# A change to a kernel

A Trainium2 kernel in raw Bass. Each change is traced through the code before it is run; then its result is given, and at the end why.

## The inputs

From the reference program:

~~~python
kernel_name = 'mk_adj_resnorm_d2_adj_r2_86e014'
~~~

The reference program's inputs, by name, type and shape:

~~~text
x: float32 [16, 512, 256]
adj: int32 [16, 512, 512]
L0_gnn_attn_w: float32 [3, 512]
L0_gnn_attn_b: float32 [3]
L0_gnn_W1: float32 [3, 256, 1024]
L0_gnn_b1: float32 [3, 1024]
L0_gnn_W2: float32 [3, 1024, 256]
L0_gnn_b2: float32 [3, 256]
L0_gnn_g1: float32 [3, 256]
L0_gnn_beta1: float32 [3, 256]
L0_gnn_g2: float32 [3, 256]
L0_gnn_beta2: float32 [3, 256]
L1_gnn_W: float32 [256, 256]
L1_gnn_a: float32 [512, 1]
~~~

## The kernel

This version passes the check below.

~~~python
import concourse.bass as bass
from concourse import mybir
from contextlib import ExitStack
B, N, D, F = 16, 512, 256, 1024
FFN_LAYERS = 3
LAST = FFN_LAYERS
LAYERS = FFN_LAYERS + 1
P = 128
NT = N // P
DT = D // P
FT = F // P
EPS = 1e-5
SLOPE = 0.2
MASKED = 9e15
TOP = 16
STREAMS = LAYERS
ORDER = (2, 1, 0, 3)
ROUNDS = B + LAYERS - 1
SLOTS = ROUNDS * LAYERS
BODY = STREAMS * LAYERS
FIRST_STEP = -3
LOOP_FIRST = (LAYERS - 1) * LAYERS + 1
LOOP_COUNT = (SLOTS - LAYERS * (LAYERS - 1) - 3 - LOOP_FIRST) // BODY
def slot(j):
    if not 0 <= j < SLOTS:
        return None
    layer = ORDER[j % LAYERS]
    b = j // LAYERS - layer
    return (layer, b) if 0 <= b < B else None
def is_ffn(j):
    return slot(j) is not None and slot(j)[0] < FFN_LAYERS
def is_last(j):
    return slot(j) is not None and slot(j)[0] == LAST
def is_skip(j):
    return slot(j) is not None and slot(j)[0] == FFN_LAYERS - 1
def is_first(j):
    return slot(j) is not None and slot(j)[0] == 0
def is_any(j):
    return slot(j) is not None
def before(kind, j):
    return sum(1 for m in range(max(0, min(j, SLOTS))) if kind(m))
class Step:
    def __init__(self, k, turn=None):
        self.k, self.turn = k, turn
    def count(self, kind, j, per, extra=0):
        c = per * before(kind, j) + extra
        if self.turn is None:
            return c
        return self.turn * (per * (before(kind, LOOP_FIRST + BODY) - before(kind, LOOP_FIRST))) + c
    def batch(self, j):
        b = slot(j)[1]
        return b if self.turn is None else self.turn * STREAMS + b
def run_steps(engine, step):
    for k in range(FIRST_STEP, LOOP_FIRST):
        step(Step(k))
    with engine.Fori(0, LOOP_COUNT) as turn:
        for k in range(LOOP_FIRST, LOOP_FIRST + BODY):
            step(Step(k, turn))
    for k in range(LOOP_FIRST + LOOP_COUNT * BODY, SLOTS + 1):
        step(Step(k))
def gnn_kernel(nc, x, adj, attn_w, attn_b, W1, b1, W2, b2, g1, beta1, g2, beta2, W, a, out):
    f32, f32r, bf16, i32 = (mybir.dt.float32, mybir.dt.float32r, mybir.dt.bfloat16, mybir.dt.int32)
    ALU = mybir.AluOpType
    ACT = mybir.ActivationFunctionType
    x_v = x.rearrange("b (t p) d -> b p t d", p=P)
    out_v = out.rearrange("b (t p) d -> b p t d", p=P)
    adj_v = adj.rearrange("b (t p) j -> b t p j", p=P)
    ctx = ExitStack()
    with ctx:
        def sb(name, shape, dt=f32):
            return ctx.enter_context(nc.sbuf_tensor(name, shape, dt))
        def bank(name):
            return ctx.enter_context(nc.psum_tensor(name, [P, 512], f32))
        def sem(name):
            return ctx.enter_context(nc.semaphore(name))
        w1h = sb("w1h", [P, FFN_LAYERS, DT, F], f32r)
        w1l = sb("w1l", [P, FFN_LAYERS, DT, F], f32r)
        w2h = sb("w2h", [P, FFN_LAYERS, FT, D], f32r)
        w2l = sb("w2l", [P, FFN_LAYERS, FT, D], f32r)
        wg = sb("wg", [P, DT, D])
        attn_b_w = sb("attn_b_w", [P, FFN_LAYERS, 2, D])
        a_b = sb("a_b", [P, 2, D])
        b2_b = sb("b2_b", [P, FFN_LAYERS, D])
        g1_b = sb("g1_b", [P, FFN_LAYERS, D])
        beta1_b = sb("beta1_b", [P, FFN_LAYERS, D])
        g2_b = sb("g2_b", [P, FFN_LAYERS, D])
        beta2_b = sb("beta2_b", [P, FFN_LAYERS, D])
        attn_bias = sb("attn_bias", [P, FFN_LAYERS])
        b1_col = sb("b1_col", [P, FFN_LAYERS * FT])
        ident = sb("ident", [P, P])
        minus_half = sb("minus_half", [P, NT])
        waited = sb("waited", [P, NT])
        feat = [sb(f"feat{q}", [P, NT, D]) for q in range(STREAMS)]
        mask = [sb(f"mask{q}", [P, NT, N], bf16) for q in range(STREAMS)]
        adj_in = sb("adj_in", [P, N // 2], i32)
        x_again = sb("x_again", [P, NT, D])
        wh = sb("wh", [P, NT, D])
        prob = [sb(f"prob{i}", [P, NT, N]) for i in range(2)]
        small = sb("small", [P, N])
        relu = sb("relu", [P, N])
        hid = [sb(f"hid{i}", [P, NT, D]) for i in range(2)]
        hTh = sb("hTh", [P, DT, N], f32r)
        hTl = sb("hTl", [P, DT, N], f32r)
        gh = sb("gh", [P, 2, N], f32r)
        gl = sb("gl", [P, 2, N], f32r)
        dot = sb("dot", [P, 2, 2, NT])
        source = sb("source", [P, 2, NT])
        carrier = sb("carrier", [P, NT])
        low = sb("low", [P, 2, NT])
        den = sb("den", [P, 2, NT])
        rden = sb("rden", [P, NT])
        top = sb("top", [P, 2, TOP])
        stats = {n: sb(f"stats_{n}", [P, NT, 6]) for n in ("att", "fin", "ffn", "skip")}
        mom = {n: sb(f"mom_{n}", [P, NT, 2]) for n in ("att", "fin", "ffn", "skip")}
        veps = {n: sb(f"veps_{n}", [P, NT]) for n in ("att", "fin", "ffn", "skip")}
        rstd = {n: sb(f"rstd_{n}", [P, NT]) for n in ("att", "fin", "ffn", "skip")}
        tb = [bank(f"tb{i}") for i in range(2)]
        fb = [bank(f"fb{i}") for i in range(2)]
        yb = [bank(f"yb{i}") for i in range(2)]
        ab = [bank(f"ab{i}") for i in range(2)]
        sj = tb[0]
        consts_loaded = sem("consts_loaded")
        ident_ready = sem("ident_ready")
        weights_in = [sem(f"weights_in{i}") for i in range(2)]
        weights_hi = sem("weights_hi")
        weights_lo = sem("weights_lo")
        x_loaded = sem("x_loaded")
        adj_loaded = sem("adj_loaded")
        diag_loaded = sem("diag_loaded")
        again_loaded = sem("again_loaded")
        stored = sem("stored")
        hT_out = sem("hT_out")
        pT_out = sem("pT_out")
        agg_out = sem("agg_out")
        sj_out = sem("sj_out")
        up_out = sem("up_out")
        down_out = sem("down_out")
        xT_out = sem("xT_out")
        wh_out = sem("wh_out")
        hTh_done = sem("hTh_done")
        pT_copied = sem("pT_copied")
        small_done = sem("small_done")
        relu_done = sem("relu_done")
        exp_done = sem("exp_done")
        gelu_done = sem("gelu_done")
        xT_copied = sem("xT_copied")
        wh_copied = sem("wh_copied")
        elu_exp = sem("elu_exp")
        hTl_done = sem("hTl_done")
        gl_done = sem("gl_done")
        dots_done = sem("dots_done")
        masked_done = sem("masked_done")
        cut_done = sem("cut_done")
        elu_in = sem("elu_in")
        ab_read = sem("ab_read")
        att_var = sem("att_var")
        att_norm = sem("att_norm")
        fin_sum = sem("fin_sum")
        fin_var = sem("fin_var")
        fin_norm = sem("fin_norm")
        ffn_sum = sem("ffn_sum")
        ffn_var = sem("ffn_var")
        ffn_norm = sem("ffn_norm")
        skip_sum = sem("skip_sum")
        skip_var = sem("skip_var")
        skip_norm = sem("skip_norm")
        mask_made = sem("mask_made")
        diag_made = sem("diag_made")
        bias_made = sem("bias_made")
        plus_b2 = sem("plus_b2")
        att_rstd = sem("att_rstd")
        fin_rstd = sem("fin_rstd")
        ffn_rstd = sem("ffn_rstd")
        skip_rstd = sem("skip_rstd")
        def stream(j):
            return slot(j)[1] % STREAMS
        chunks = []
        for l in range(FFN_LAYERS):
            for d in range(DT):
                chunks.append((W1[l].rearrange("(d p) n -> p d n", p=P)[:, d, :],
                               w1h[:, l, d, :], w1l[:, l, d, :]))
            for h in range(2):
                rows = slice(h * FT // 2, (h + 1) * FT // 2)
                chunks.append((W2[l].rearrange("(f p) n -> p f n", p=P)[:, rows, :],
                               w2h[:, l, rows, :].rearrange("p f n -> p (f n)"),
                               w2l[:, l, rows, :].rearrange("p f n -> p (f n)")))
        def staged(c):
            return hid[c % 2][:, :, :].rearrange("p t d -> p (t d)")
        def load_views():
            yield wg[:, :, :], W.rearrange("(d p) n -> p d n", p=P)
            yield attn_b_w[:, :, :, :].rearrange("p l s d -> p (l s d)"), attn_w.rearrange("l d -> (l d)")
            yield a_b[:, :, :].rearrange("p s d -> p (s d)"), a.rearrange("d o -> (d o)")
            for dst, src in ((b2_b, b2), (g1_b, g1), (beta1_b, beta1), (g2_b, g2), (beta2_b, beta2)):
                yield dst[:, :, :].rearrange("p l d -> p (l d)"), src.rearrange("l d -> (l d)")
            yield attn_bias[:, :], attn_b
        N_CONSTS = 10
        block = ctx.enter_context(nc.Block())
        @block.sync
        def _(sp):
            for n, (dst, src) in enumerate(load_views()):
                if n:
                    src = src.partition_broadcast(P)
                sp.dma_start(dst, src).then_inc(consts_loaded, 16)
            with nc.allow_non_contiguous_dma(reason="one small load of a bias, turned"):
                sp.dma_start(b1_col[:, :], b1.rearrange("l (f p) -> p (l f)", p=P)).then_inc(consts_loaded, 16)
            for c, (src, hi, lo) in enumerate(chunks):
                if c >= 2:
                    sp.wait_ge(weights_lo, c - 1)
                dst = staged(c)
                if len(src.shape) == 3:
                    dst = dst.rearrange("p (f n) -> p f n", n=D)
                sp.dma_start(dst, src).then_inc(weights_in[c % 2], 16)
            def step(s):
                k = s.k
                if is_skip(k):
                    if before(is_skip, k):
                        sp.wait_ge(skip_sum, s.count(is_skip, k, 1))
                    sp.dma_start(x_again[:, :, :], x_v[s.batch(k)]).then_inc(again_loaded, 16)
                j = k + 3
                if is_first(j):
                    for u in range(2 * NT):
                        if u == 0 and before(is_last, j):
                            sp.wait_ge(diag_made, s.count(is_last, j, NT))
                        elif u or before(is_first, j):
                            sp.wait_ge(mask_made, s.count(is_first, j, 2 * NT, u))
                        cols = slice(u % 2 * (N // 2), (u % 2 + 1) * (N // 2))
                        sp.dma_start(adj_in[:, :], adj_v[s.batch(j), u // 2][:, cols]).then_inc(adj_loaded, 16)
                    if is_last(k):
                        sp.wait_ge(fin_sum, s.count(is_last, k + 1, 1))
                    sp.dma_start(feat[stream(j)][:, :, :], x_v[s.batch(j)]).then_inc(x_loaded, 16)
                if is_last(j):
                    for t in range(NT):
                        if t == 0 and is_first(j - 1):
                            sp.wait_ge(mask_made, s.count(is_first, j, 2 * NT))
                        else:
                            sp.wait_ge(diag_made, s.count(is_last, j, NT, t))
                        sp.dma_start(adj_in[:, 0:P], adj_v[s.batch(j), t][:, t * P:(t + 1) * P])\
                          .then_inc(diag_loaded, 16)
                if is_last(k - 1):
                    sp.wait_ge(fin_norm, s.count(is_last, k, 1))
                    sp.dma_start(out_v[s.batch(k - 1)], hid[(k - 1) % 2][:, :, :]).then_inc(stored, 16)
            run_steps(sp, step)
            sp.wait_ge(stored, 16 * B)
        @block.gpsimd
        def _(pool):
            g = nc.gpsimd
            g.memset(ident[:, :], 0.0).then_inc(ident_ready, 1)
            g.memset(minus_half[:, :], -0.5).then_inc(ident_ready, 1)
            pool.wait_ge(ident_ready, 2)
            g.affine_select(out=ident[:, :], in_=ident[:, :], compare_op=ALU.not_equal, fill=1.0,
                            base=0, pattern=[[-1, P]], channel_multiplier=1).then_inc(ident_ready, 1)
            pool.wait_ge(ident_ready, 3)
            pool.wait_ge(consts_loaded, 16 * N_CONSTS)
            def power(kind):
                return g.tensor_tensor(rstd[kind][:, :], veps[kind][:, :], minus_half[:, :], ALU.pow)
            def may_wait():
                g.tensor_tensor(waited[:, :], minus_half[:, :], minus_half[:, :], ALU.mult)
                pool.drain()
            def make_mask(s, j, u):
                q, t, h = stream(j), u // 2, u % 2
                pool.wait_ge(adj_loaded, s.count(is_first, j, 16 * 2 * NT, 16 * u + 16))
                may_wait()
                half = mask[q][:, t, h * (N // 2):(h + 1) * (N // 2)]
                made = g.tensor_scalar(half, adj_in[:, :], 0.0, -MASKED, ALU.is_le, ALU.mult)
                if t * P // (N // 2) == h:
                    pool.drain()
                    diag = mask[q][:, t, t * P:(t + 1) * P]
                    made = g.affine_select(out=diag, in_=diag, compare_op=ALU.not_equal, fill=0.0, base=0,
                                           pattern=[[-1, P]], channel_multiplier=1)
                made.then_inc(mask_made, 1)
            def make_diagonal(s, j, t):
                pool.wait_ge(diag_loaded, s.count(is_last, j, 16 * NT, 16 * t + 16))
                may_wait()
                g.tensor_scalar(mask[stream(j)][:, t, t * P:(t + 1) * P], adj_in[:, 0:P], 0.0, -MASKED,
                                ALU.is_le, ALU.mult).then_inc(diag_made, 1)
            def masks(s, j, t):
                if is_first(j):
                    make_mask(s, j, 2 * t)
                    make_mask(s, j, 2 * t + 1)
                if is_last(j):
                    make_diagonal(s, j, t)
            def score_bias(s, j, t):
                if t == 0:
                    pool.wait_ge(small_done, s.count(is_any, j + 1, 1))
                    pool.wait_ge(mask_made, s.count(is_first, j + 1, 2 * NT))
                    if before(is_last, j + 1):
                        pool.wait_ge(diag_made, s.count(is_last, j + 1, NT))
                g.tensor_tensor(prob[j % 2][:, t, :], small[:, :], mask[stream(j)][:, t, :], ALU.add)\
                 .then_inc(bias_made, 1)
            def step(s):
                k = s.k
                if is_ffn(k):
                    l = slot(k)[0]
                    pool.wait_ge(hT_out, s.count(is_ffn, k + 1, DT))
                    h = hid[k % 2][:, :, :]
                    bias = b2_b[:, l:l + 1, :].to_broadcast([P, NT, D])
                    g.tensor_tensor(h, h, bias, ALU.add).then_inc(plus_b2, 1)
                masks(s, k + 3, 0)
                masks(s, k + 3, 1)
                if is_skip(k - 1):
                    pool.wait_ge(skip_var, s.count(is_skip, k, 1))
                    power("skip").then_inc(skip_rstd, 1)
                masks(s, k + 3, 2)
                if is_any(k + 2):
                    score_bias(s, k + 2, 0)
                    score_bias(s, k + 2, 1)
                if is_ffn(k + 1):
                    pool.wait_ge(att_var, s.count(is_ffn, k + 2, 1))
                    power("att").then_inc(att_rstd, 1)
                if is_any(k + 2):
                    score_bias(s, k + 2, 2)
                    score_bias(s, k + 2, 3)
                if is_last(k):
                    pool.wait_ge(fin_var, s.count(is_last, k + 1, 1))
                    power("fin").then_inc(fin_rstd, 1)
                if is_ffn(k):
                    pool.wait_ge(ffn_var, s.count(is_ffn, k + 1, 1))
                    power("ffn").then_inc(ffn_rstd, 1)
                masks(s, k + 3, 3)
            run_steps(pool, step)
        @block.scalar
        def _(act):
            ac = nc.scalar
            for c, (src, hi, lo) in enumerate(chunks):
                act.wait_ge(weights_in[c % 2], 16 * (c // 2 + 1))
                ac.activation(hi, staged(c), ACT.Copy).then_inc(weights_hi, 1)
            act.wait_ge(consts_loaded, 16 * N_CONSTS)
            def exponentials(s, j, t):
                act.wait_ge(masked_done, s.count(is_any, j, NT, t + 1))
                p = prob[j % 2][:, t, :]
                ac.activation(p, p, ACT.Exp, bias=low[:, j % 2, t:t + 1], scale=-1.0,
                              accum_out=den[:, j % 2, t:t + 1]).then_inc(exp_done, 1)
            def copy_pT(s, j, t):
                act.wait_ge(pT_out, s.count(is_any, j, NT, t + 1))
                bank = tb[1] if is_last(j) else tb[t % 2]
                ac.activation(prob[j % 2][:, t, :], bank[:, :], ACT.Copy).then_inc(pT_copied, 1)
            def source_scores(s, j, t):
                if t == 0:
                    act.wait_ge(sj_out, s.count(is_any, j + 1, 1))
                    if before(is_any, j):
                        act.wait_ge(bias_made, s.count(is_any, j, NT))
                    ac.activation(small[:, :], sj[:, :], ACT.Copy, scale=SLOPE).then_inc(small_done, 1)
                if before(is_any, j) or t:
                    act.wait_ge(masked_done, s.count(is_any, j, NT, t))
                ac.activation(relu[:, :], sj[:, :], ACT.Relu, bias=source[:, j % 2, t:t + 1], scale=1.0 - SLOPE)\
                  .then_inc(relu_done, 1)
            def step(s):
                k = s.k
                for t in range(NT):
                    if is_any(k + 1):
                        exponentials(s, k + 1, t)
                    if is_ffn(k) and t in (1, 2):
                        d = t - 1
                        act.wait_ge(hT_out, s.count(is_ffn, k, DT, d + 1))
                        ac.activation(hTh[:, d, :], tb[d][:, :], ACT.Copy).then_inc(hTh_done, 1)
                if is_last(k):
                    act.wait_ge(elu_in, s.count(is_last, k + 1, 1))
                    ac.activation(wh[:, :, :], wh[:, :, :], ACT.Exp).then_inc(elu_exp, 1)
                for f in range(FT):
                    if is_ffn(k):
                        l = slot(k)[0]
                        act.wait_ge(up_out, s.count(is_ffn, k, FT, f + 1))
                        if f >= 2:
                            act.wait_ge(down_out, s.count(is_ffn, k, FT, f - 1))
                        b = b1_col[:, l * FT + f:l * FT + f + 1]
                        ac.activation(gh[:, f % 2, :], fb[f % 2][:, :], ACT.Gelu, bias=b)
                        ac.activation(fb[f % 2][:, :], fb[f % 2][:, :], ACT.Gelu, bias=b).then_inc(gelu_done, 1)
                    if is_last(k + 1):
                        if f == 6:
                            copy_pT(s, k + 1, 0)
                        if f >= 4 and is_any(k + 2):
                            source_scores(s, k + 2, f - 4)
                        if f == 7:
                            for t in range(1, NT):
                                copy_pT(s, k + 1, t)
                    else:
                        if is_any(k + 1) and 2 <= f <= 4:
                            if f == 2:
                                copy_pT(s, k + 1, 0)
                            copy_pT(s, k + 1, f - 1)
                        if f >= 4 and is_any(k + 2):
                            source_scores(s, k + 2, f - 4)
                j = k + 3
                if is_last(j):
                    for d in range(DT):
                        act.wait_ge(xT_out, s.count(is_last, j, DT, d + 1))
                        ac.activation(prob[j % 2][:, d, :], tb[d][:, :], ACT.Copy).then_inc(xT_copied, 1)
                    if before(is_last, j):
                        act.wait_ge(fin_sum, s.count(is_last, j, 1))
                    for h in range(2):
                        act.wait_ge(wh_out, s.count(is_last, j, 2, h + 1))
                        rows = wh[:, 2 * h:2 * h + 2, :].rearrange("p t d -> p (t d)")
                        ac.activation(rows, ab[h][:, :], ACT.Copy).then_inc(wh_copied, 1)
            run_steps(act, step)
        @block.vector
        def _(dve):
            v = nc.vector
            for c, (src, hi, lo) in enumerate(chunks):
                dve.wait_ge(weights_hi, c + 1)
                v.tensor_tensor(lo, staged(c), hi.bitcast(f32), ALU.subtract).then_inc(weights_lo, 1)
            dve.wait_ge(consts_loaded, 16 * N_CONSTS)
            def moments(kind, rows, done):
                dve.drain()
                for t in range(NT):
                    v.bn_aggr(mom[kind][:, t, :], stats[kind][:, t, :])
                dve.drain()
                v.tensor_scalar(veps[kind][:, :], mom[kind][:, :, 1], EPS, None, ALU.add).then_inc(done, 1)
            def variance(kind, rows, done):
                dve.drain()
                for t in range(NT):
                    v.bn_stats(stats[kind][:, t, :], rows[:, t, :])
                moments(kind, rows, done)
            def centre(kind, rows, gamma):
                for t in range(NT):
                    v.scalar_tensor_tensor(out=rows[:, t, :], in0=rows[:, t, :], scalar=mom[kind][:, t, 0:1],
                                           in1=gamma, op0=ALU.subtract, op1=ALU.mult)
                dve.drain()
            def scale(kind, rows, dst, beta, done):
                for t in range(NT):
                    last = v.scalar_tensor_tensor(out=dst[:, t, :], in0=rows[:, t, :], scalar=rstd[kind][:, t:t + 1],
                                                  in1=beta, op0=ALU.mult, op1=ALU.add)
                last.then_inc(done, 1)
            def normalise(kind, rows, done):
                for t in range(NT):
                    last = v.tensor_scalar(rows[:, t, :], rows[:, t, :], mom[kind][:, t, 0:1],
                                           rstd[kind][:, t:t + 1], ALU.subtract, ALU.mult)
                last.then_inc(done, 1)
            def cut(s, j, t):
                p, rest = prob[j % 2][:, t, :], ab[1][:, :]
                dve.wait_ge(exp_done, s.count(is_any, j, NT, t + 1))
                v.tensor_copy(carrier[:, t:t + 1], minus_half[:, t:t + 1])
                v.max(top[:, t % 2, 0:8], p)
                dve.drain()
                v.match_replace(rest, top[:, t % 2, 0:8], p, -1.0)
                dve.drain()
                v.max(top[:, t % 2, 8:16], rest)
                dve.drain()
                v.scalar_tensor_tensor(out=p, in0=p, scalar=top[:, t % 2, TOP - 1:TOP], in1=p,
                                       op0=ALU.is_ge, op1=ALU.mult).then_inc(cut_done, 1)
            def masked_scores(s, j, t):
                dve.wait_ge(relu_done, s.count(is_any, j, NT, t + 1))
                dve.wait_ge(bias_made, s.count(is_any, j, NT, t + 1))
                v.tensor_copy(carrier[:, t:t + 1], minus_half[:, t:t + 1])
                p = prob[j % 2][:, t, :]
                v.tensor_tensor_reduce(out=p, in0=p, in1=relu[:, :], scale=-1.0, scalar=3e38, op0=ALU.add,
                                       op1=ALU.min, accum_out=low[:, j % 2, t:t + 1]).then_inc(masked_done, 1)
            def dots(s, j, n):
                l = slot(j)[0]
                if l == LAST:
                    rows, vec = wh, a_b[:, n, :]
                    dve.wait_ge(wh_copied, s.count(is_last, j + 1, 2))
                else:
                    rows, vec = feat[stream(j)], attn_b_w[:, l, n, :]
                    if l == 0:
                        dve.wait_ge(x_loaded, s.count(is_first, j + 1, 16))
                for t in range(NT):
                    v.tensor_tensor_reduce(out=prob[j % 2][:, 2 * n + t // 2, t % 2 * D:(t % 2 + 1) * D],
                                           in0=rows[:, t, :], in1=vec, scale=1.0, scalar=0.0, op0=ALU.mult,
                                           op1=ALU.add, accum_out=dot[:, j % 2, n, t:t + 1])
                if n == 1:
                    dve.drain()
                    bias = 0.0 if l == LAST else attn_bias[:, l:l + 1]
                    v.tensor_scalar(source[:, j % 2, :], dot[:, j % 2, 0, :], bias, 1.0 - SLOPE,
                                    ALU.add, ALU.mult).then_inc(dots_done, 1)
            def attended(s, j, h):
                q, rows = stream(j), hid[j % 2]
                if h == 0:
                    dve.drain()
                    if is_last(j - 2) or is_last(j) and not is_any(j - 2) and before(is_last, j):
                        dve.wait_ge(stored, s.count(is_last, j, 16))
                    dve.wait_ge(exp_done, s.count(is_any, j + 1, NT))
                    v.reciprocal(rden[:, :], den[:, j % 2, :])
                    dve.drain()
                dve.wait_ge(agg_out, s.count(is_any, j, NT, 2 * h + 2))
                for t in (2 * h, 2 * h + 1):
                    got = ab[h][:, (t % 2) * D:(t % 2 + 1) * D]
                    if is_last(j):
                        last = v.tensor_scalar(rows[:, t, :], got, rden[:, t:t + 1], None, ALU.mult)
                    else:
                        last = v.scalar_tensor_tensor(out=rows[:, t, :], in0=got, scalar=rden[:, t:t + 1],
                                                      in1=feat[q][:, t, :], op0=ALU.mult, op1=ALU.add)
                last.then_inc(ab_read, 1)
                if not is_last(j):
                    dve.drain()
                    for t in (2 * h, 2 * h + 1):
                        v.bn_stats(stats["att"][:, t, :], rows[:, t, :])
            def step(s):
                k = s.k
                if is_ffn(k):
                    for d in range(DT):
                        dve.wait_ge(hTh_done, s.count(is_ffn, k, DT, d + 1))
                        v.tensor_tensor(hTl[:, d, :], tb[d][:, :], hTh[:, d, :].bitcast(f32), ALU.subtract)\
                         .then_inc(hTl_done, 1)
                if is_last(k):
                    attended(s, k, 0)
                    attended(s, k, 1)
                    dve.drain()
                    v.tensor_scalar(wh[:, :, :], hid[k % 2][:, :, :], 0.0, None, ALU.min).then_inc(elu_in, 1)
                if is_ffn(k - 1):
                    l, q, h = slot(k - 1)[0], stream(k - 1), hid[(k - 1) % 2]
                    centre("ffn", h, g2_b[:, l, :])
                    dve.wait_ge(ffn_rstd, s.count(is_ffn, k, 1))
                    scale("ffn", h, feat[q], beta2_b[:, l, :], ffn_norm)
                    dve.drain()
                if is_skip(k - 1):
                    dve.wait_ge(again_loaded, s.count(is_skip, k, 16))
                    v.tensor_tensor(feat[q][:, :, :], feat[q][:, :, :], x_again[:, :, :], ALU.add)\
                     .then_inc(skip_sum, 1)
                    variance("skip", feat[q], skip_var)
                if is_last(k - 1):
                    dve.wait_ge(fin_rstd, s.count(is_last, k, 1))
                    normalise("fin", hid[(k - 1) % 2], fin_norm)
                for f in range(FT):
                    if is_ffn(k):
                        dve.wait_ge(gelu_done, s.count(is_ffn, k, FT, f + 1))
                        v.tensor_tensor(gl[:, f % 2, :], fb[f % 2][:, :], gh[:, f % 2, :].bitcast(f32), ALU.subtract)\
                         .then_inc(gl_done, 1)
                    if f < 2 and is_any(k + 2):
                        dots(s, k + 2, f)
                    if f == 2 and is_skip(k - 1):
                        dve.wait_ge(skip_rstd, s.count(is_skip, k, 1))
                        normalise("skip", feat[q], skip_norm)
                    if is_last(k + 1) and 2 <= f < 6:
                        cut(s, k + 1, f - 2)
                    if is_ffn(k + 1):
                        l1, h1 = slot(k + 1)[0], hid[(k + 1) % 2]
                        if f == 3:
                            attended(s, k + 1, 0)
                        if f == 5:
                            attended(s, k + 1, 1)
                            moments("att", h1, att_var)
                        if f == 6:
                            centre("att", h1, g1_b[:, l1, :])
                        if f == 7:
                            dve.wait_ge(att_rstd, s.count(is_ffn, k + 2, 1))
                            scale("att", h1, h1, beta1_b[:, l1, :], att_norm)
                    if f >= 4 and is_any(k + 2):
                        masked_scores(s, k + 2, f - 4)
                if is_last(k):
                    h = hid[k % 2]
                    dve.wait_ge(elu_exp, s.count(is_last, k + 1, 1))
                    v.scalar_tensor_tensor(out=wh[:, :, :], in0=wh[:, :, :], scalar=-1.0,
                                           in1=feat[stream(k)][:, :, :], op0=ALU.add, op1=ALU.add)
                    dve.drain()
                    v.scalar_tensor_tensor(out=h[:, :, :], in0=h[:, :, :], scalar=0.0, in1=wh[:, :, :],
                                           op0=ALU.max, op1=ALU.add).then_inc(fin_sum, 1)
                    variance("fin", h, fin_var)
                if is_ffn(k):
                    h = hid[k % 2]
                    dve.wait_ge(down_out, s.count(is_ffn, k + 1, FT))
                    dve.wait_ge(plus_b2, s.count(is_ffn, k + 1, 1))
                    for i in range(2):
                        rows = h[:, 2 * i:2 * i + 2, :].rearrange("p t d -> p (t d)")
                        last = v.tensor_tensor(rows, yb[i][:, :], rows, ALU.add)
                    last.then_inc(ffn_sum, 1)
                    variance("ffn", h, ffn_var)
            run_steps(dve, step)
        @block.tensor
        def _(pe):
            te = nc.tensor
            pe.wait_ge(ident_ready, 3)
            pe.wait_ge(consts_loaded, 16 * N_CONSTS)
            pe.wait_ge(weights_lo, len(chunks))
            def transpose4(dst, tiles):
                for n, tile in enumerate(tiles):
                    last = te.transpose(dst[:, n * P:(n + 1) * P], tile, ident[:, :])
                return last
            def targets(s, j):
                pe.wait_ge(dots_done, s.count(is_any, j + 1, 1))
                if is_last(j - 1) and is_ffn(j - 2):
                    pe.wait_ge(hTh_done, s.count(is_ffn, j - 2, DT, 1))
                    pe.wait_ge(hTl_done, s.count(is_ffn, j - 2, DT, 1))
                if is_ffn(j - 1):
                    pe.wait_ge(pT_copied, s.count(is_any, j - 1, NT, 3))
                if before(is_any, j):
                    pe.wait_ge(relu_done, s.count(is_any, j, NT))
                if before(is_last, j + 1):
                    pe.wait_ge(xT_copied, s.count(is_last, j + 1, DT))
                transpose4(sj, [dot[:, j % 2, 1, t:t + 1].to_broadcast([P, P]) for t in range(NT)])\
                    .then_inc(sj_out, 1)
            def turn(s, j, t):
                k = j - 1
                if is_last(j):
                    pe.wait_ge(cut_done, s.count(is_last, j, NT, t + 1))
                else:
                    pe.wait_ge(exp_done, s.count(is_any, j, NT, t + 1))
                b = 1 if is_last(j) else t % 2
                if t == b and not is_last(j):
                    if is_ffn(k):
                        pe.wait_ge(hTh_done, s.count(is_ffn, k, DT, b + 1))
                        pe.wait_ge(hTl_done, s.count(is_ffn, k, DT, b + 1))
                    elif before(is_any, j):
                        pe.wait_ge(relu_done, s.count(is_any, j + 1, NT))
                        pe.wait_ge(pT_copied, s.count(is_any, j, NT))
                elif is_last(j):
                    if t:
                        pe.wait_ge(pT_copied, s.count(is_any, j, NT, t))
                    elif is_ffn(k):
                        pe.wait_ge(hTh_done, s.count(is_ffn, k, DT, b + 1))
                        pe.wait_ge(hTl_done, s.count(is_ffn, k, DT, b + 1))
                else:
                    pe.wait_ge(pT_copied, s.count(is_any, j, NT, t - 1))
                if t < 2 and before(is_last, j + 2):
                    pe.wait_ge(xT_copied, s.count(is_last, j + 2, DT))
                transpose4(tb[b], [prob[j % 2][:, t, i * P:(i + 1) * P] for i in range(NT)]).then_inc(pT_out, 1)
            def aggregate(s, j, t):
                x_rows = wh if is_last(j) else feat[stream(j)]
                if t % 2 == 0:
                    if before(is_any, j):
                        pe.wait_ge(ab_read, s.count(is_any, j, 2))
                    if before(is_last, j + 2):
                        pe.wait_ge(wh_copied, s.count(is_last, j + 2, 2))
                pe.wait_ge(pT_copied, s.count(is_any, j, NT, t + 1))
                for i in range(NT):
                    last = te.matmul(ab[t // 2][:, (t % 2) * D:(t % 2 + 1) * D],
                                     prob[j % 2][:, t, i * P:(i + 1) * P], x_rows[:, i, :],
                                     start=(i == 0), stop=(i == NT - 1))
                last.then_inc(agg_out, 1)
            def up(s, k, f):
                l = slot(k)[0]
                if f >= 2:
                    pe.wait_ge(gl_done, s.count(is_ffn, k, FT, f - 1))
                elif before(is_ffn, k):
                    pe.wait_ge(gl_done, s.count(is_ffn, k, FT))
                cols = slice(f * P, (f + 1) * P)
                for n, (w, h) in enumerate([(w1h, hTh), (w1l, hTh), (w1h, hTl)]):
                    for d in range(DT):
                        if f == 0 and n != 1:
                            pe.wait_ge((hTh_done, None, hTl_done)[n], s.count(is_ffn, k, DT, d + 1))
                        last = te.matmul(fb[f % 2][:, :], w[:, l, d, cols], h[:, d, :],
                                         start=(n == 0 and d == 0), stop=(n == 2 and d == DT - 1))
                last.then_inc(up_out, 1)
            def down(s, k, f):
                l = slot(k)[0]
                if f == 0 and before(is_ffn, k):
                    pe.wait_ge(ffn_sum, s.count(is_ffn, k, 1))
                pe.wait_ge(gl_done, s.count(is_ffn, k, FT, f + 1))
                for t in range(NT):
                    rows = yb[t // 2][:, (t % 2) * D:(t % 2 + 1) * D]
                    for n, (g, w) in enumerate([(gh, w2h), (gh, w2l), (gl, w2h)]):
                        last = te.matmul(rows, g[:, f % 2, t * P:(t + 1) * P], w[:, l, f, :],
                                         start=(f == 0 and n == 0 and t % 2 == 0),
                                         stop=(f == FT - 1 and n == 2), skip_group_check=True)
                last.then_inc(down_out, 1)
            def step(s):
                k = s.k
                if is_ffn(k):
                    pe.wait_ge(att_norm, s.count(is_ffn, k + 1, 1))
                    pe.wait_ge(pT_copied, s.count(is_any, k + 1, NT))
                    if before(is_any, k + 2):
                        pe.wait_ge(relu_done, s.count(is_any, k + 2, NT))
                    if before(is_last, k + 3):
                        pe.wait_ge(xT_copied, s.count(is_last, k + 3, DT))
                    for d in range(DT):
                        transpose4(tb[d], [hid[k % 2][:, t, d * P:(d + 1) * P] for t in range(NT)]).then_inc(hT_out, 1)
                    up(s, k, 0)
                    up(s, k, 1)
                for f in range(FT):
                    if is_ffn(k):
                        down(s, k, f)
                        if f + 2 < FT:
                            up(s, k, f + 2)
                    if is_last(k + 1):
                        if f == 2 and is_any(k + 2):
                            targets(s, k + 2)
                        if f >= 4:
                            turn(s, k + 1, f - 4)
                        if f >= 5:
                            aggregate(s, k + 1, f - 5)
                        if f == 7:
                            aggregate(s, k + 1, 3)
                    else:
                        if is_any(k + 1):
                            if f == 0:
                                turn(s, k + 1, 0)
                                turn(s, k + 1, 1)
                            if f in (1, 2):
                                turn(s, k + 1, f + 1)
                            if 1 <= f <= 4:
                                aggregate(s, k + 1, f - 1)
                        if f == 2 and is_any(k + 2):
                            targets(s, k + 2)
                j = k + 3
                if is_last(j):
                    q = stream(j)
                    pe.wait_ge(skip_norm, s.count(is_skip, k, 1))
                    pe.wait_ge(pT_copied, s.count(is_any, k + 2, NT))
                    pe.wait_ge(relu_done, s.count(is_any, k + 3, NT))
                    pe.wait_ge(ab_read, s.count(is_any, k + 2, 2))
                    for d in range(DT):
                        transpose4(tb[d], [feat[q][:, t, d * P:(d + 1) * P] for t in range(NT)]).then_inc(xT_out, 1)
                    for d in range(DT):
                        pe.wait_ge(xT_copied, s.count(is_last, j, DT, d + 1))
                    for t in range(NT):
                        for d in range(DT):
                            last = te.matmul(ab[t // 2][:, (t % 2) * D:(t % 2 + 1) * D],
                                             prob[j % 2][:, d, t * P:(t + 1) * P], wg[:, d, :],
                                             start=(d == 0), stop=(d == DT - 1))
                        if t % 2:
                            last.then_inc(wh_out, 1)
            run_steps(pe, step)
_INS = ["x", "adj", "L0_gnn_attn_w", "L0_gnn_attn_b", "L0_gnn_W1", "L0_gnn_b1", "L0_gnn_W2", "L0_gnn_b2",
        "L0_gnn_g1", "L0_gnn_beta1", "L0_gnn_g2", "L0_gnn_beta2", "L1_gnn_W", "L1_gnn_a"]
_OUT = (B, N, D)
def kernel(**inputs):
    import numpy as np
    import concourse.bacc as bacc
    from concourse import mybir as mb
    from concourse.bass_utils import run_bass_kernel_spmd
    nc = bacc.Bacc("TRN2", target_bir_lowering=False, num_devices=1)
    arrays, args = {}, []
    for name in _INS:
        v = np.ascontiguousarray(inputs[name])
        arrays[f"in_{name}"] = v
        args.append(nc.dram_tensor(f"in_{name}", v.shape, mb.dt.from_np(v.dtype), kind="ExternalInput").ap())
    args.append(nc.dram_tensor("out_0", _OUT, mb.dt.float32, kind="ExternalOutput").ap())
    gnn_kernel(nc, *args)
    r = run_bass_kernel_spmd(nc, [arrays], core_ids=[0])
    return r.results[0]["out_0"]
~~~

## The check

Each version is built for the chip and then run in the instruction-level simulator with its race detector on. The run must end, and the outputs must be finite and agree with the reference within bounds. A version can fail by a data race, a semaphore race, a deadlock, NaN or inf, wrong values, a read of memory that it has not written, or a refusal by the build. The simulator fills memory that was never written with NaN and refuses most reads of bytes that still belong to an earlier tile. The race detector takes semaphore waits and drains, with what follows from them, as order. Queue order serves between TensorE's matmuls and transposes, except in the row-tile case below; on another engine it does not order a compute instruction's write after an earlier compute instruction's read, whatever the distance. It also counts as data races, when nothing orders them, two engines on one PSUM bank and 32-partition quadrant, reads included; two matmuls from different row tiles of one tiling mode into one bank and quadrant; and two Pool instructions in which different Q7 cores both read or both write the same 16 partitions, the cores being counted from each operand's start partition. A wait on an engine's compute instruction covers its earlier compute instructions. Most reads of SBUF or PSUM bytes last written under another tensor's name are refused, padding included.

## Change 1, to the kernel above

~~~diff
--- before.py
+++ after.py
@@ -64,7 +64,7 @@
     ACT = mybir.ActivationFunctionType
     x_v = x.rearrange("b (t p) d -> b p t d", p=P)
     out_v = out.rearrange("b (t p) d -> b p t d", p=P)
-    adj_v = adj.rearrange("b (t p) j -> b t p j", p=P)
+    adj_v = adj.rearrange("b (t p) j -> b p t j", p=P)
     ctx = ExitStack()
     with ctx:
         def sb(name, shape, dt=f32):
@@ -92,7 +92,6 @@
         waited = sb("waited", [P, NT])
         feat = [sb(f"feat{q}", [P, NT, D]) for q in range(STREAMS)]
         mask = [sb(f"mask{q}", [P, NT, N], bf16) for q in range(STREAMS)]
-        adj_in = sb("adj_in", [P, N // 2], i32)
         x_again = sb("x_again", [P, NT, D])
         wh = sb("wh", [P, NT, D])
         prob = [sb(f"prob{i}", [P, NT, N]) for i in range(2)]
@@ -218,24 +217,9 @@
                     sp.dma_start(x_again[:, :, :], x_v[s.batch(k)]).then_inc(again_loaded, 16)
                 j = k + 3
                 if is_first(j):
-                    for u in range(2 * NT):
-                        if u == 0 and before(is_last, j):
-                            sp.wait_ge(diag_made, s.count(is_last, j, NT))
-                        elif u or before(is_first, j):
-                            sp.wait_ge(mask_made, s.count(is_first, j, 2 * NT, u))
-                        cols = slice(u % 2 * (N // 2), (u % 2 + 1) * (N // 2))
-                        sp.dma_start(adj_in[:, :], adj_v[s.batch(j), u // 2][:, cols]).then_inc(adj_loaded, 16)
                     if is_last(k):
                         sp.wait_ge(fin_sum, s.count(is_last, k + 1, 1))
                     sp.dma_start(feat[stream(j)][:, :, :], x_v[s.batch(j)]).then_inc(x_loaded, 16)
-                if is_last(j):
-                    for t in range(NT):
-                        if t == 0 and is_first(j - 1):
-                            sp.wait_ge(mask_made, s.count(is_first, j, 2 * NT))
-                        else:
-                            sp.wait_ge(diag_made, s.count(is_last, j, NT, t))
-                        sp.dma_start(adj_in[:, 0:P], adj_v[s.batch(j), t][:, t * P:(t + 1) * P])\
-                          .then_inc(diag_loaded, 16)
                 if is_last(k - 1):
                     sp.wait_ge(fin_norm, s.count(is_last, k, 1))
                     sp.dma_start(out_v[s.batch(k - 1)], hid[(k - 1) % 2][:, :, :]).then_inc(stored, 16)
@@ -256,39 +240,47 @@
             def may_wait():
                 g.tensor_tensor(waited[:, :], minus_half[:, :], minus_half[:, :], ALU.mult)
                 pool.drain()
-            def make_mask(s, j, u):
-                q, t, h = stream(j), u // 2, u % 2
-                pool.wait_ge(adj_loaded, s.count(is_first, j, 16 * 2 * NT, 16 * u + 16))
-                may_wait()
-                half = mask[q][:, t, h * (N // 2):(h + 1) * (N // 2)]
-                made = g.tensor_scalar(half, adj_in[:, :], 0.0, -MASKED, ALU.is_le, ALU.mult)
-                if t * P // (N // 2) == h:
-                    pool.drain()
-                    diag = mask[q][:, t, t * P:(t + 1) * P]
-                    made = g.affine_select(out=diag, in_=diag, compare_op=ALU.not_equal, fill=0.0, base=0,
-                                           pattern=[[-1, P]], channel_multiplier=1)
-                made.then_inc(mask_made, 1)
-            def make_diagonal(s, j, t):
-                pool.wait_ge(diag_loaded, s.count(is_last, j, 16 * NT, 16 * t + 16))
-                may_wait()
-                g.tensor_scalar(mask[stream(j)][:, t, t * P:(t + 1) * P], adj_in[:, 0:P], 0.0, -MASKED,
-                                ALU.is_le, ALU.mult).then_inc(diag_made, 1)
+            def load_adjacency(s, j):
+                if is_first(j):
+                    if before(is_any, j - 2):
+                        pool.wait_ge(bias_made, s.count(is_any, j - 2, NT))
+                        may_wait()
+                    g.dma_start(mask[stream(j)][:, :, :], adj_v[s.batch(j)]).then_inc(adj_loaded, 16)
+                if is_last(j):
+                    pool.wait_ge(bias_made, s.count(is_any, j - 6, NT))
+                    may_wait()
+                    for t in range(NT):
+                        cols = slice(t * P, (t + 1) * P)
+                        g.dma_start(mask[stream(j)][:, t, cols], adj_v[s.batch(j)][:, t, cols])\
+                         .then_inc(diag_loaded, 16)
             def masks(s, j, t):
                 if is_first(j):
-                    make_mask(s, j, 2 * t)
-                    make_mask(s, j, 2 * t + 1)
+                    if t == 0:
+                        pool.wait_ge(adj_loaded, s.count(is_first, j + 1, 16))
+                        may_wait()
+                    tile = mask[stream(j)][:, t, :]
+                    g.tensor_scalar(tile, tile, 0.0, -MASKED, ALU.is_le, ALU.mult)
+                    pool.drain()
+                    diag = mask[stream(j)][:, t, t * P:(t + 1) * P]
+                    g.affine_select(out=diag, in_=diag, compare_op=ALU.not_equal, fill=0.0, base=0,
+                                    pattern=[[-1, P]], channel_multiplier=1).then_inc(mask_made, 1)
                 if is_last(j):
-                    make_diagonal(s, j, t)
+                    if t == 0:
+                        pool.wait_ge(diag_loaded, s.count(is_last, j + 1, 16 * NT))
+                        may_wait()
+                    diag = mask[stream(j)][:, t, t * P:(t + 1) * P]
+                    g.tensor_scalar(diag, diag, 0.0, -MASKED, ALU.is_le, ALU.mult).then_inc(diag_made, 1)
             def score_bias(s, j, t):
                 if t == 0:
                     pool.wait_ge(small_done, s.count(is_any, j + 1, 1))
-                    pool.wait_ge(mask_made, s.count(is_first, j + 1, 2 * NT))
+                    pool.wait_ge(mask_made, s.count(is_first, j + 1, NT))
                     if before(is_last, j + 1):
                         pool.wait_ge(diag_made, s.count(is_last, j + 1, NT))
                 g.tensor_tensor(prob[j % 2][:, t, :], small[:, :], mask[stream(j)][:, t, :], ALU.add)\
                  .then_inc(bias_made, 1)
             def step(s):
                 k = s.k
+                load_adjacency(s, k + 4)
                 if is_ffn(k):
                     l = slot(k)[0]
                     pool.wait_ge(hT_out, s.count(is_ffn, k + 1, DT))
~~~

### Trace

**Step 1. The hunks.**
- `adj_v` changes from `b t p j` to `b p t j`, so `adj_v[b]` is [128, 4, 512].
- `adj_in` (1 KiB per partition) is removed.
- In SP, both adjacency loops go, with their waits on `mask_made` and `diag_made`. The loads of `feat`, on `x_loaded`, stay.
- In Pool, `load_adjacency` issues DMAs into `mask[q]`, incrementing `adj_loaded` and `diag_loaded`, behind waits on `bias_made`.
- `masks` now works in place on `mask[q]`, and `mask_made` rises NT per batch instead of 2·NT.
- `score_bias` waits for NT per batch.
- `step` calls `load_adjacency(s, k + 4)` first.

**Step 2. Operands of the new DMAs.** The source `adj_v[s.batch(j)]` is [128, 4, 512] int32 and the destination `mask[q][:, :, :]` is [128, 4, 512] bf16, so the DMA casts. The Trainium skill's DMA page allows a cast on the GpSimd path only, and these are `g.dma_start`. The diagonal pieces are [128, 128] on both sides, with source row t·128+p and columns t·128 to t·128+127, which is the diagonal block of row block t. The partition is dim 0 on the SBUF side. The shapes and the engine are legal.

**Step 3. Values.** The conversion keeps the sign and zero, so `is_le 0.0` then `mult -MASKED` gives the old mask. The `tensor_scalar` runs in place, element by element. `pool.drain()` stands before the `affine_select` on the same diagonal. For the last layer the diagonal is reloaded raw, then masked in place. The values are unchanged.

**Step 4. Does a first-layer load overwrite a mask still being read?** Batch b has slots 4b+2, 4b+5, 4b+8 and 4b+15. Its buffer was last used by batch b-4 at slot 4b-1, which is j-3. `score_bias` for that slot runs in step j-5, and the load runs at the head of step j-4 after `bias_made` reaches NT times the active slots below j-2. For j=18 that includes slot 15. For j=62, third turn, static j=30 counts below 28 plus 2·16, which includes slot 59. For j=2, `before(is_any, 0)` is 0 and nothing has used `mask0`. Every wait is met by Pool's own earlier increments, so none can block.

**Step 5. The same for the diagonal load.** For j=15 the wait covers slots below 9: slots 2, 5, 6 and 8, value 16. Slot 8 is the layer-2 use of batch 0 and its last use before slot 15. Pool's earlier `affine_select` instructions precede those `score_bias` instructions and are covered. Loads for slots 14 and 15 overlap in time but go to `mask3` and `mask0`.

**Step 6. Counts of the changed semaphores.** `adj_loaded` has one DMA per batch, issued in step j-4 and waited for in step j-3 with `count(is_first, j + 1, 16)`: 16 for j=2, 64 for j=14. The next is issued only in step j, after that wait on the same queue. `diag_loaded` has four DMAs and a wait for all 64 of them, so no partial value is used. `mask_made` gets four increments and `score_bias` asks for `NT` per batch; for slot 2 that is 4, all made in step -1. The loop stride is 4 first slots and 4 last slots per 16. These close.

**Step 7. What did the removed SP waits hold back?** What remains for a first slot is:

`if is_last(k): sp.wait_ge(fin_sum, ...)`
`sp.dma_start(feat[stream(j)][:, :, :], x_v[s.batch(j)]).then_inc(x_loaded, 16)`

Tracing SP after the weight chunks:
- k=-1, j=2: DMA into `feat0`, `x_loaded` +16.
- k=3, j=6: `is_last(3)` is false because slot 3 has b=-3. DMA into `feat1`, no wait.
- k=7, j=10: slot 7 has b=-2. DMA into `feat2`, no wait.
- k=8: `is_skip(8)` is true but `before(is_skip, 8)` is 0, so `x_again` is loaded without a wait.
- k=11, j=14: slot 11 has b=-1. DMA into `feat3`, no wait.
- k=12: the first remaining SP wait, `skip_sum` ≥ 1.

Four DMAs that increment `x_loaded` are therefore issued with nothing between them. The buffers are fresh, so there is no overwrite. The question is whether the semaphore still tells them apart.

**Step 8. The reader.** DVE in `dots(s, 2, 0)`, at step k=0, does `dve.wait_ge(x_loaded, s.count(is_first, j + 1, 16))`, which is `x_loaded` ≥ 16, then reads `feat0`. Slots 6, 10 and 14 wait for 32, 48 and 64. When DVE waits for 16, up to 64 increments may be in flight from four DMAs. The Trainium skill's DMA page states that a DMA's increments come from up to 16 engines finishing independently, that completion is not FIFO per issuing engine, and that two DMAs in flight on one semaphore can satisfy a wait before the first has landed. A value of 16 can be 15 from the first and 1 from the second. The wait no longer identifies its increments.

**Step 9. Was that ordered before the change?** For j=6 the old SP had to see `mask_made` ≥ 15 (u=7) before issuing the `feat1` load. Pool made those masks in step 3, after its step 2, where `pool.wait_ge(hT_out, 2)` depends on PE's transpose of slot 2, hence on `att_norm` and on DVE having passed `x_loaded` ≥ 16. So the second `x_loaded` DMA used to follow the first wait. No other line supplies that order now: Pool's new DMAs do not touch SP, and SP waits on nothing in steps -1 to 11.

**Step 10. Could timing hide it?** The issue order on SP is not completion order, and the detector judges by waits and drains. DVE does not start `dots` for slot 2 until all twelve `weights_lo` subtractions are issued, while SP needs only `weights_lo` ≥ 10 for its last chunk and is then free. The loads of `feat1` to `feat3` have no ordering edge after DVE's wait on any schedule.

**Step 11. Remaining places.** From k=15 on, `fin_sum` of slot k guards the `feat` load. By that point DVE has passed all earlier `x_loaded` waits (slot 14's in step 12), so the steady state is sound: slot 18's load follows the wait for 64. `again_loaded` has one DMA in flight, since each `x_again` load after the first waits for `skip_sum`, which follows DVE's `again_loaded` wait. `stored` is separated by `fin_norm` and the `hid` reuse. Only the first four `x_loaded` DMAs are exposed.

**Step 12. Weighing.** The mask path closes through `bias_made`, `adj_loaded` and `diag_loaded`. The fault is the lost throttle on SP: the wait for `x_loaded` ≥ 16 can be met by increments of the loads for slots 2, 6, 10 and 14. An unprotected read of `feat0` follows from it, but it is met through the semaphore first. The forecast is a semaphore race on `x_loaded`, at DVE's first `dots`.

Verdict before the run: it fails with a semaphore race (chance of passing: 6 in 100).

### Result

The version failed with a semaphore race.

~~~text
SemaphoreRace: DVE (I-3345) waits for semaphore $106 x_loaded >= 16, which can be met by SP (I-84) (incremented it to 16) and also by SP (I-88) (incremented it to 64): on hardware the wait may pass after either.
~~~

## Trying a fix

Step 8 found this fault, with the lost order in step 9: DVE's x_loaded >= 16 in `dots` is for slot 2, while SP (I-84) raises it to 16 and SP (I-88) to 64, slot 14's load. Each load must follow DVE's previous x_loaded wait; dots_done supplies that.

~~~diff
--- before.py
+++ after.py
@@ -218,4 +218,6 @@
                 j = k + 3
                 if is_first(j):
+                    if before(is_first, j):
+                        sp.wait_ge(dots_done, s.count(is_any, k, 1))
                     if is_last(k):
                         sp.wait_ge(fin_sum, s.count(is_last, k + 1, 1))
~~~

Slots 6, 10 and 14 now load after dots_done reaches 1, 3 and 6, thus after DVE's x_loaded waits for 16, 32 and 48. Those dots fall in DVE steps 0, 4 and 8, before the SP steps 3, 7 and 11, and need no later SP load, so no deadlock arises. The loop stride is 16 active slots. The main risk left is a second fault on the new mask loads, whose waits appear to close. Chance of passing: 90 in 100.

The patched version passed the check.

The run confirms that the added wait closes the reported race and that no second failure shows in the simulator; the patched version was not run on a chip. The patch cures the fault. The try's sentence that each load must follow DVE's previous `x_loaded` wait is too strict. A load issued after the increments that this wait counts have all arrived would be safe too, for example after SP's own wait on `x_loaded`. The chosen wait gives up issuing the `feat1` to `feat3` loads at once. From slot 18 on the new wait adds no order, since `fin_sum` already implies it. No other place to mend shows.

## Why change 1 failed

The deciding rule is in the message and in the Trainium skill's DMA page: up to 16 engines post increments independently, and two DMAs in flight on one semaphore can fill a count before the first has landed. Before the change, SP's `mask_made` waits, up to 15 for slot 6, held the next load behind DVE's first wait. The page reports stale data on trn2, so a chip may read unfinished `feat0` bytes (not run).

The trace in hindsight. The forecast was right. Steps 7 to 9 hold and decided it: four `x_loaded` DMAs with no SP wait between them, the reader's threshold, and the old `mask_made` chain that had separated them. Recounted: `mask_made` 15 before the `feat1` load, `bias_made` 16 for the slot 15 diagonal, twelve chunks with the last gated at 10, and slot 14's wait in step 12. The patched version, whose only edit is the added wait, passed. For the simulator that bears out steps 2 to 6: the casting Pool DMAs, the in-place masks and their `bias_made` guards. It does not test step 11's claim that only the first four loads were exposed, because the new wait also stands before the later ones; the `fin_sum` line supports that claim in the code.

To carry over. When a change takes loads and their waits off a DMA queue, check every remaining DMA that shares a completion semaphore, start-up iterations included. An increment that a reader's wait does not count must be ordered after that wait, or after all the increments that the wait counts. Where neither order remains, restore one of them or give the transfers in flight separate semaphores.
